# Attention inner schedule: start point of the maxima pass, a deferred and grouped schedule for the value-weighting matmuls, and the matching shifts on ScalarE, VectorE and TensorE

A Trainium2 kernel in raw Bass, reviewed for correctness before it was run.

## The reference

~~~python
import numpy as np
import jax
import jax.numpy as jnp
def _softmax(x, axis=-1):
    return jax.nn.softmax(x, axis=axis)
def _gelu(x):
    return jax.nn.gelu(x, approximate=True)
def _silu(x):
    return jax.nn.silu(x)
def _sigmoid(x):
    return jax.nn.sigmoid(x)
def _layernorm(x, axis=-1, eps=1e-05):
    m = jnp.mean(x, axis=axis, keepdims=True)
    v = jnp.var(x, axis=axis, keepdims=True)
    return (x - m) / jnp.sqrt(v + eps)
def _scatter_add(tgt, idx, src, axis=0):
    return tgt.at[idx].add(src)
def _segment_sum(src, seg, n):
    return jax.ops.segment_sum(src, seg, n)
kernel_name = 'mk_macaron_d1_jaxref_r8_251d3d'
def setup_inputs(seed: int=0):
    np.random.seed(seed)
    _w = jnp.asarray
    def _L0_attn_setup():
        import jax, jax.numpy as jnp
        import numpy as np
        B, T, C, H = (2, 256, 128, 16)
        R = 32
        LORA_SCALE = 0.5
        HD = C // H
        def lora_linear(x, w, b, la, lb):
            return x @ w.T + b + LORA_SCALE * (x @ la.T @ lb.T)
        key = jax.random.key(seed)
        ks = jax.random.split(key, 8)
        std = 0.02
        return {'x': jax.random.normal(ks[0], (B, T, C), jnp.float32), 'w_attn': jax.random.normal(ks[1], (3 * C, C), jnp.float32) * std, 'b_attn': jnp.zeros((3 * C,), jnp.float32), 'la_attn': jax.random.normal(ks[2], (R, C), jnp.float32) * std, 'lb_attn': jax.random.normal(ks[3], (3 * C, R), jnp.float32) * std, 'w_proj': jax.random.normal(ks[4], (C, C), jnp.float32) * std, 'b_proj': jnp.zeros((C,), jnp.float32), 'la_proj': jax.random.normal(ks[5], (R, C), jnp.float32) * std, 'lb_proj': jax.random.normal(ks[6], (C, R), jnp.float32) * std}
    _L0_attn_in = _L0_attn_setup()
    def _L0_ffn_setup():
        import jax, jax.numpy as jnp
        import numpy as np
        NUM_EXPERTS = 8
        IN_FEATURES = 128
        HIDDEN_FEATURES = 512
        GATE_DIM = 16
        EPS = 0.0001
        key = jax.random.key(seed)
        ks = jax.random.split(key, 7)
        hidden_states = jax.random.normal(ks[0], (1, 256, IN_FEATURES), dtype=jnp.float32)
        wg_red = jax.random.normal(ks[1], (GATE_DIM, IN_FEATURES), dtype=jnp.float32) * 0.02
        wg = jax.random.normal(ks[2], (NUM_EXPERTS, GATE_DIM), dtype=jnp.float32)
        w1 = jax.random.uniform(ks[3], (NUM_EXPERTS, IN_FEATURES, HIDDEN_FEATURES), dtype=jnp.float32)
        b1 = jax.random.uniform(ks[4], (NUM_EXPERTS, HIDDEN_FEATURES), dtype=jnp.float32)
        w2 = jax.random.uniform(ks[5], (NUM_EXPERTS, HIDDEN_FEATURES, IN_FEATURES), dtype=jnp.float32)
        b2 = jax.random.uniform(ks[6], (NUM_EXPERTS, IN_FEATURES), dtype=jnp.float32)
        return {'hidden_states': hidden_states, 'wg_red': wg_red, 'wg': wg, 'w1': w1, 'b1': b1, 'w2': w2, 'b2': b2}
    _L0_ffn_in = _L0_ffn_setup()
    _d = {'L0_attn_x': _L0_attn_in['x'], 'L0_attn_w_attn': _L0_attn_in['w_attn'], 'L0_attn_b_attn': _L0_attn_in['b_attn'], 'L0_attn_la_attn': _L0_attn_in['la_attn'], 'L0_attn_lb_attn': _L0_attn_in['lb_attn'], 'L0_attn_w_proj': _L0_attn_in['w_proj'], 'L0_attn_b_proj': _L0_attn_in['b_proj'], 'L0_attn_la_proj': _L0_attn_in['la_proj'], 'L0_attn_lb_proj': _L0_attn_in['lb_proj'], 'L0_ffn_wg_red': _L0_ffn_in['wg_red'], 'L0_ffn_wg': _L0_ffn_in['wg'], 'L0_ffn_w1': _L0_ffn_in['w1'], 'L0_ffn_b1': _L0_ffn_in['b1'], 'L0_ffn_w2': _L0_ffn_in['w2'], 'L0_ffn_b2': _L0_ffn_in['b2']}
    _x0 = _d['L0_attn_x']
    _d['L0_attn_x'] = jax.random.normal(jax.random.fold_in(jax.random.key(seed), 1), (4, 1024, 128), dtype=_x0.dtype)
    del _x0
    return _d
def reference(L0_attn_x, L0_attn_w_attn, L0_attn_b_attn, L0_attn_la_attn, L0_attn_lb_attn, L0_attn_w_proj, L0_attn_b_proj, L0_attn_la_proj, L0_attn_lb_proj, L0_ffn_wg_red, L0_ffn_wg, L0_ffn_w1, L0_ffn_b1, L0_ffn_w2, L0_ffn_b2):
    def _L0_attn_ref(x, w_attn, b_attn, la_attn, lb_attn, w_proj, b_proj, la_proj, lb_proj):
        import jax, jax.numpy as jnp
        import numpy as np
        B, T, C, H = (2, 256, 128, 16)
        R = 32
        LORA_SCALE = 0.5
        HD = C // H
        def lora_linear(x, w, b, la, lb):
            return x @ w.T + b + LORA_SCALE * (x @ la.T @ lb.T)
        Bsz, Tlen, Cdim = x.shape
        qkv = lora_linear(x, w_attn, b_attn, la_attn, lb_attn)
        q, k, v = jnp.split(qkv, 3, axis=2)
        rs = lambda t: t.reshape(Bsz, Tlen, H, HD).transpose(0, 2, 1, 3)
        q, k, v = (rs(q), rs(k), rs(v))
        att = jnp.einsum('bhqd,bhkd->bhqk', q, k) * (1.0 / np.sqrt(HD))
        causal = jnp.tril(jnp.ones((Tlen, Tlen), dtype=bool))
        att = jnp.where(causal[None, None], att, -jnp.inf)
        att = jax.nn.softmax(att, axis=-1)
        y = jnp.einsum('bhqk,bhkd->bhqd', att, v)
        y = y.transpose(0, 2, 1, 3).reshape(Bsz, Tlen, Cdim)
        return lora_linear(y, w_proj, b_proj, la_proj, lb_proj)
    def _L0_ffn_ref(hidden_states, wg_red, wg, w1, b1, w2, b2):
        import jax, jax.numpy as jnp
        import numpy as np
        NUM_EXPERTS = 8
        IN_FEATURES = 128
        HIDDEN_FEATURES = 512
        GATE_DIM = 16
        EPS = 0.0001
        b, t, c = hidden_states.shape
        x = hidden_states.reshape(-1, c)
        xr = x @ wg_red.T
        wg_unit = wg / jnp.maximum(jnp.linalg.norm(wg, axis=1, keepdims=True), EPS)
        logits = xr @ wg_unit.T
        gates = jax.nn.softmax(logits, axis=1)
        indices_s = jnp.argmax(gates, axis=1)
        scores = jnp.max(gates, axis=1)
        E = wg.shape[0]
        out = jnp.zeros_like(x)
        for e in range(E):
            mask = (indices_s == e).astype(x.dtype)[:, None]
            h = jax.nn.gelu(x @ w1[e] + b1[e], approximate=False)
            out = out + mask * (h @ w2[e] + b2[e])
        out = out * scores[:, None]
        return out.reshape(b, t, c)
    x = L0_attn_x
    x = x + 0.5 * _L0_ffn_ref(_layernorm(x, axis=-1), L0_ffn_wg_red, L0_ffn_wg, L0_ffn_w1, L0_ffn_b1, L0_ffn_w2, L0_ffn_b2)
    x = x + _L0_attn_ref(_layernorm(x, axis=-1), L0_attn_w_attn, L0_attn_b_attn, L0_attn_la_attn, L0_attn_lb_attn, L0_attn_w_proj, L0_attn_b_proj, L0_attn_la_proj, L0_attn_lb_proj)
    x = x + 0.5 * _L0_ffn_ref(_layernorm(x, axis=-1), L0_ffn_wg_red, L0_ffn_wg, L0_ffn_w1, L0_ffn_b1, L0_ffn_w2, L0_ffn_b2)
    return x
_drawn_inputs = setup_inputs
def setup_inputs(seed=0):
    import zlib
    import numpy as np
    out = dict(_drawn_inputs(seed))
    spreads = {'L0_attn_b_attn': (0.0, 0.8), 'L0_attn_b_proj': (0.0, 1.657)}
    factors = {'L0_attn_w_attn': 8.0,
     'L0_attn_la_attn': 8.0,
     'L0_attn_lb_attn': 8.0,
     'L0_attn_w_proj': 8.0,
     'L0_attn_la_proj': 8.0,
     'L0_attn_lb_proj': 8.0,
     'L0_ffn_b1': 4.024,
     'L0_ffn_b2': 22.454}
    for name, (base, spread) in spreads.items():
        noise = np.random.default_rng([zlib.crc32(name.encode()), seed]).standard_normal(out[name].shape)
        drawn = base * np.exp(spread * noise) if base else spread * noise
        out[name] = jnp.asarray(drawn.astype(out[name].dtype))
    for name, factor in factors.items():
        out[name] = (out[name] * factor).astype(out[name].dtype)
    return out
~~~

## The kernel before

This version deadlocked:

~~~text
DeadlockException: Deadlock detected!
simulate(): machine quiescent with 23 timeline(s) still parked — deadlock:
  core 0 I-11359: parked on SemWait { wait: SyncWait { sync_type: semaphore, id: 180, ant_name: Some("nm_done"), wait_mode: sem_ge_reg, wait_value: None, wait_reg: Some("SP_tmp_276") }, receive_overhead_ns: 0 }
  core 0 I-11384: parked on SemWait { wait: SyncWait { sync_type: semaphore, id: 177, ant_name: Some("max_free"), wait_mode: sem_ge_reg, wait_value: None, wait_reg: Some("Pool_tmp_800") }, receive_overhead_ns: 8 }
  core 0 I-2534: parked on SemWait { wait: SyncWait { sync_type: semaphore, id: 176, ant_name: Some("max_mul"), wait_mode: sem_ge_imm, wait_value: Some(102), wait_reg: None }, receive_overhead_ns: 7 }
  core 0 I-2537: parked on DeviceAcquire { device: Engine { engine: DVE, component: WAIT_STAGE }, role: OTHER, parts: DeviceParts { mask: 65535, mode: 0 } }
  core 0 I-4811: parked on SemWait { wait: SyncWait { sync_type: semaphore, id: 188, ant_name: Some("prob_free"), wait_mode: sem_ge_reg, wait_value: None, wait_reg: Some("Activation_tmp_4808") }, receive_overhead_ns: 8 }
  core 0 I-4813: parked on DeviceAcquire { device: Engine { engine: Activation, component: WAIT_STAGE }, role: OTHER, parts: DeviceParts { mask: 65535, mode: 0 } }
  core 0 I-7452: parked on DeviceAcquire { device: Engine { engine: PE, component: WAIT_STAGE }, role: OTHER, parts: DeviceParts { mask: 65535, mode: 0 } }
[cut]
~~~

Parts that the change does not touch are left out, as marked.

~~~python
from contextlib import ExitStack
import concourse.bass as bass
from concourse import mybir
P = 128
ALU = mybir.AluOpType
ACT = mybir.ActivationFunctionType
F32 = mybir.dt.float32
BF16 = mybir.dt.bfloat16
I32 = mybir.dt.int32
U32 = mybir.dt.uint32
AX_X = mybir.AxisListType.X
LN_EPS = 1e-5
NORM_EPS = 1e-4
LORA_SCALE = 0.5
BRANCH = 0.5
STAGE = 3
LOWEST = -3.0e38
HEADS = 16
G4 = 4
DMA = 16
Q_PARTS = (0, 0, 0, 1, 1, 1, 2)
K_PARTS = (0, 1, 2, 0, 1, 2, 0)
STACK_RUNS = 3
def macaron_kernel(nc, x, w_attn, b_attn, la_attn, lb_attn, w_proj, b_proj, la_proj, lb_proj,
                   wg_red, wg, w1, b1, w2, b2, out):
    B, T, C = x.shape
    N = B * T
    NT = N // P
    NG = NT // G4
    E, _, F = w1.shape
    FK = F // P
    GD = wg.shape[1]
    R = la_attn.shape[0]
    NS = NT + E - 1
    HD = C // HEADS
    SCALE = float(HD) ** -0.5
    QUADS = HEADS // 4
    QT = T // P
    CW = 512
    NCH = T // CW
    DIAG = CW // P
    SR = len(Q_PARTS) * HD
    KR = SR + 3
    STEPS = [(c, j) for c in range(NCH) for j in range(DIAG * (c + 1))]
    NSTEP = len(STEPS)
    CHUNKS = [(i, kc, pr, hh) for i in range(QT) for kc in range(i // DIAG + 1) for pr in range(2) for hh in range(2)]
    NP1 = len(CHUNKS)
    TURN_AT = 4
    MAX_START = 2
    MAX_ITEMS = NP1 + 1
    NQ = B * QUADS
    PRING = 3
    assert C == P and NSTEP % PRING == 0 and NT % 8 == 0
    assert NP1 % (N // CW - NCH) == 0 and MAX_START % 2 == 0 and DIAG % 2 == 0
    def diag(t):
        c, j = STEPS[t]
        return j >= DIAG * c
    def width(t):
        c, j = STEPS[t]
        return CW - P * max(0, j - DIAG * c)
    def max_plan():
        work, load = [0], [0]
        for i, kc, _, _ in CHUNKS:
            work.append(work[-1] + min(512, (i + 1) * P - kc * 512) + P // 2)
        plan = [None] * NSTEP
        start = 0
        for k in range(0, NSTEP, 2):
            t = (MAX_START + k) % NSTEP
            load.append(load[-1] + width(t) + width(t + 1))
        for k in range(0, NSTEP, 2):
            t = (MAX_START + k) % NSTEP
            end = min(range(NP1 + 1), key=lambda n: abs(work[n] * load[-1] - load[k // 2 + 1] * work[-1]))
            cut = [start + (end - start) * j // 6 for j in range(7)]
            places = [(2 if t >= MAX_START else 1, range(cut[j], cut[j + 1])) for j in range(6)]
            plan[t], plan[t + 1] = places[:2], places[2:]
            start = end
        return plan
    MAX_PLAN = max_plan()
    EARLY = max(r.stop for places in MAX_PLAN for ahead, r in places if ahead == 2)
    NDIAG = sum(diag(t) for t in range(NSTEP))
    with ExitStack() as ctx:
        def sb(name, shape, dt):
            return ctx.enter_context(nc.sbuf_tensor(name, shape, dt))
        def sem(name):
            return ctx.enter_context(nc.semaphore(name))
        def dram(name, shape, dt):
            return nc.dram_tensor(name, shape, dt, kind="Internal").ap()
        ps = ctx.enter_context(nc.psum_tensor("ps", [P, 8, 512], F32))
        x_sb = sb("x_sb", [P, NT, C], F32)
        z_sb = sb("z_sb", [P, NT, C], F32)
        zT = sb("zT", [P, N], F32)
        w1_sb = sb("w1_sb", [P, E, F], F32)
        w2_sb = sb("w2_sb", [P, E, FK, C], F32)
        b1_rows = sb("b1_rows", [P, E * F], BF16)
        b2_rows = sb("b2_rows", [P, E * C], BF16)
        w_all = sb("w_all", [P, 4 * C], F32)
        wgate = sb("wgate", [P, E], F32)
        b_qkv = sb("b_qkv", [P, 3], F32)
        bv_all = sb("bv_all", [P, C], F32)
        bp_all = sb("bp_all", [P, C], F32)
        ident = sb("ident", [P, P], F32)
        ones_bf = sb("ones_bf", [P, P], BF16)
        before = sb("before", [P, P], BF16)
        causal = sb("causal", [P, 512], F32)
        rev = sb("rev", [P, E], F32)
        minus_half = sb("minus_half", [P, NT], F32)
        starts = sb("starts", [1, NS], F32)
        stats = sb("stats", [P, NT, 6], F32)
        lnw = sb("lnw", [P, 6, NT], F32)
        mean = sb("mean", [P, NT], F32)
        rstd = sb("rstd", [P, NT], F32)
        logit = sb("logit", [P, NT, E], F32)
        gtmp = sb("gtmp", [P, NT, E], F32)
        slot_of = sb("slot_of", [P, NT, E], F32)
        gexp = sb("gexp", [P, NT, E], F32)
        gmax = sb("gmax", [P, 3, NT], F32)
        score = sb("score", [P, NT], F32)
        onehot = sb("onehot", [P, NT, E], BF16)
        scanA = sb("scanA", [P, NT // 2 + NT, E], F32)
        scanB = sb("scanB", [P, NT // 2 + NT, E], F32)
        cnt_i = sb("cnt_i", [P, 2, E], I32)
        padA = sb("padA", [P, E // 2 + E], F32)
        padB = sb("padB", [P, E // 2 + E], F32)
        ebase = sb("ebase", [P, E], F32)
        pos_f = sb("pos_f", [P, NT], F32)
        pos = sb("pos", [P, NT], I32)
        ecmp = sb("ecmp", [1, NS, E - 1], F32)
        etab_f = sb("etab_f", [1, NS], F32)
        etab = sb("etab", [1, NS], I32)
        AW = 2 * (4 * 2 * T // 2) + 4 * QT * P + PRING * 4 * CW + 384
        arena = sb("arena", [P, AW], F32)
        def carve(at, words):
# ... lines 133 to 151 left out
        rf, at = carve(at, 2 * CW)
        parts, at = carve(at, 2 * 3 * CW)
        q_stk = q_stk.bitcast(BF16).rearrange("p (s r t) -> p s r t", s=4, r=2)
        k_stk = k_stk.bitcast(BF16).rearrange("p (s r t) -> p s r t", s=4, r=2)
# ... lines 156 to 158 left out
        rf = rf.rearrange("p (r n) -> p r n", r=2)
        parts = parts.bitcast(BF16).rearrange("p (b r s n) -> p b r s n", b=2, r=2, s=3)
        v_all = sb("v_all", [P, NT, C], F32)
        yraw = sb("yraw", [P, NCH, CW], F32)
        rden = sb("rden", [P, NCH, DIAG, 4], F32)
        junk = sb("junk", [P, 2, 512], BF16)
        mx = sb("mx", [P, 2, 4, QT], F32)
# ... lines 166 to 184 left out
        BF_W = E * (F + C) // P
# ... lines 186 to 197 left out
        TILE_STEPS = NS + 3
        FIRST = 8
        LAST = FIRST + 4 * ((NS - FIRST) // 4)
        def tile_steps(eng, step):
            for s in range(FIRST):
                step(s, s % 4, s // 4)
            with eng.Fori(FIRST // 4, LAST // 4) as turn:
                for r in range(4):
                    step(turn * 4 + r, r, turn)
            for s in range(LAST, TILE_STEPS):
                step(s, s % 4, s // 4)
        def runs(s, lag):
            return not isinstance(s, int) or 0 <= s - lag < NS
        def later(s, lag):
            return not isinstance(s, int) or s - lag >= 0
        def per_ring(r):
            return (NS - r + 3) // 4
# ... lines 215 to 218 left out
        CONSTS = 16
# ... lines 220 to 233 left out
        SMALL_LOADS = 9
# ... lines 235 to 251 left out
        OUT_RUN = STACK_RUNS * DMA
        NQK = N // CW
        def quads(eng, quad):
            with eng.Fori(0, B - 1) as b:
                for r in range(QUADS):
                    quad(b, r, b * QUADS + r)
            for r in range(QUADS):
                quad(B - 1, r, (B - 1) * QUADS + r)
        BATCH_STEPS = QUADS * NSTEP
        def score_steps(eng, step, head, tail):
            def at(b, g):
                q, t = divmod(g, NSTEP)
                step(b, q, b * QUADS + q, t)
            for g in range(head):
                at(0, g)
# ... lines 267 to 269 left out
            for g in range(head, BATCH_STEPS + tail):
                at(B - 1, g)
        def real(u):
            return not isinstance(u, int) or 0 <= u < NQ
        def first(u):
            return isinstance(u, int) and u == 0
        def chunk_item(u, n):
            return n if first(u) else u * MAX_ITEMS + (n - 1 + (n >= TURN_AT))
        def turn_item(u):
            return (u + 1) * MAX_ITEMS + (TURN_AT - 1 if real(u + 1) else -1)
        def chunk_bank(u, r, n):
            return 5 + (n if first(u) else r * MAX_ITEMS + n - 1 + (n >= TURN_AT)) % 2
        def turn_bank(u, r):
            return 5 + ((r + 1) * MAX_ITEMS + (TURN_AT if real(u + 1) else 0) - 1) % 2
        PV_BANK = (4, 7)
        def stored(eng, n):
# ... lines 286 to 288 left out
        def attention_sp(sp):
            rows = stack_d.rearrange("w h (d k) n -> w (h d) k n", d=HD)
            def store(n):
                for w in range(2):
                    sp.wait_ge(parts_done, n * 2 + (w + 1))
                    cols = slice(n * CW, (n + 1) * CW)
                    for k0, blocks, src in (((0, 3, parts[:, n % 2, w, 0:1, :].broadcast_to([P, 3, CW])),
                                             (3, 3, parts[:, n % 2, w, 1:2, :].broadcast_to([P, 3, CW])),
                                             (6, 1, parts[:, n % 2, w, 2:3, :])),
                                            ((0, 3, parts[:, n % 2, w, :, :]), (3, 3, parts[:, n % 2, w, :, :]), (6, 1, parts[:, n % 2, w, 0:1, :])))[w]:
                        sp.dma_start(rows[w, :, k0:k0 + blocks, cols], src).then_inc(qk_out[n % 2][w], DMA)
            def load_stack(b, r, u):
# ... lines 301 to 305 left out
            def pass_maxima(r, u):
                sp.wait_ge(nm_done, u + 1)
                if not isinstance(u, int) or u > 0:
                    sp.wait_ge(nm_in, u * 2 * DMA)
                sp.dma_start(nm_d.rearrange("s m q -> m s q"), nm_parts[:]).then_inc(nm_out, DMA)
# ... lines 311 to 324 left out
            def quad(b, r, u):
                if real(u + 2):
                    load_stack(b + (r + 2) // QUADS, (r + 2) % QUADS, u + 2)
                if real(u + 1):
                    pass_maxima((r + 1) % QUADS, u + 1)
            quads(sp, quad)
        def attention_pool(pool):
# ... lines 332 to 342 left out
            def split_maxima(u):
                pool.wait_ge(max_free, turn_item(u) + 3)
                if not first(u):
                    pool.wait_ge(nm_out, u * DMA)
                pool.sem_inc(passed_pool, 1)
                pool.tensor_copy(nm_parts[:, 0, :], nm[:, 0, :]).then_inc(nm_pool, 1)
                pool.wait_ge(nm_pool, u * 3 + 1)
                pool.tensor_tensor(nm[:, 1, :], nm[:, 0, :], nm_parts[:, 0, :], ALU.subtract).then_inc(nm_pool, 1)
                pool.wait_ge(nm_pool, u * 3 + 2)
                pool.sem_inc(passed_pool, 1)
                pool.tensor_copy(nm_parts[:, 1, :], nm[:, 1, :]).then_inc(nm_pool, 1)
                pool.wait_ge(nm_pool, u * 3 + 3)
                pool.tensor_tensor(nm_parts[:, 2, :], nm[:, 1, :], nm_parts[:, 1, :], ALU.subtract).then_inc(nm_done, 1)
            split_maxima(0)
            def quad(b, r, u):
                if real(u + 1):
                    values(b + (r + 1) // QUADS, (r + 1) % QUADS, u + 1)
                for t in range(NSTEP):
                    if t == MAX_START and real(u + 1):
                        split_maxima(u + 1)
                    if diag(t):
                        for g in range(2):
                            pool.wait_ge(exp_done[g], u * NSTEP + (t + 1))
                            pool.sem_inc(passed_pool, 1)
                            tri = prob[:, t % PRING, g, :, 0:P]
                            pool.affine_select(out=tri, in_=tri, compare_op=ALU.is_ge, fill=0.0, base=0,
                                               pattern=[[0, 2], [1, P]], channel_multiplier=-1).then_inc(causal_done, 1)
            quads(pool, quad)
        def attention_act(act):
            act.wait_ge(small_in, SMALL_LOADS * DMA)
            for n in range(NQK):
                for w in range(2):
                    act.wait_ge(qk_put, n * 2 + (w + 1))
                    if n > 0:
                        act.wait_ge(rest_got, n * 2 + (w - 1))
                    act.activation(vf[:, w, :], ps[:, 2 + w, :], ACT.Identity, bias=b_qkv[:, w:w + 1]).then_inc(v32_got, 1)
                    act.wait_ge(v32_got, n * 2 + (w + 1))
                    if n > 1:
                        act.wait_ge(qk_out[n % 2][w], n // 2 * OUT_RUN)
                    act.copy(parts[:, n % 2, w, 0, :], vf[:, w, :]).then_inc(hi_got, 1)
                for w in range(2):
                    act.wait_ge(rest_got, n * 2 + (w + 1))
                    act.copy(parts[:, n % 2, w, 1, :], rf[:, w, :]).then_inc(mid_got, 1)
            stored(act, NQK)
            def take_sums(u, c):
                act.wait_ge(prob_free, u * NSTEP + (PRING + (DIAG, NSTEP)[c]))
                act.copy(yraw[:, c, :], ps[:, PV_BANK[c], :]).then_inc(sums_got, 1)
            def step(b, q, u, t):
                n = width(t)
                if real(u):
                    for g in range(2):
                        act.wait_ge(score_mul[g], u * NSTEP + (t + 1))
                        act.wait_ge(prob_free, u * NSTEP + (t + 1))
                        act.activation(prob[:, t % PRING, g, :, 0:n], ps[:, 2 * g:2 * g + 2, 0:n], ACT.Exp,
                                       scale=SCALE).then_inc(exp_done[g], 1)
                if t == 0 and real(u - 1):
                    take_sums(u - 1, 1)
                if t == DIAG and real(u):
                    take_sums(u, 0)
            score_steps(act, step, 2, 2)
            for g in range(NG):
                act.wait_ge(yt_put, g + 1)
                act.copy(zT[:, g * 512:(g + 1) * 512], ps[:, g % 2, :]).then_inc(yt_got, 1)
        def prepare_attention(v, put, own):
            v.wait_ge(wt_put, 1)
            put(v.tensor_copy(w_all[:], ps[:, 6, :]))
            v.tensor_copy(lbT[:], ps[0:R, 7, :]).then_inc(wt_got, 1)
            v.wait_ge(wt_put, 2)
            own()
            v.scalar_tensor_tensor(out=w_all[:], in0=ps[:, 6, :], scalar=LORA_SCALE, in1=w_all[:],
                                   op0=ALU.mult, op1=ALU.add).then_inc(wt_got, 1)
        def attention_dve(v, moments):
            for g in range(NG):
                v.wait_ge(v_mul, g + 1)
                v.tensor_tensor(v_all[:, G4 * g:G4 * (g + 1), :], ps[:, 4 + g % 2, :].rearrange("p (a c) -> p a c", a=G4),
                                bv_all[:].unsqueeze(1).broadcast_to([P, G4, C]), ALU.add).then_inc(v_got, 1)
            def qk_rest(n):
                for w in range(2):
                    v.wait_ge(hi_got, n * 2 + (w + 1))
                    if n > 0:
                        v.wait_ge(parts_done, n * 2 + (w - 1))
                    v.tensor_tensor(rf[:, w, :], vf[:, w, :], parts[:, n % 2, w, 0, :], ALU.subtract).then_inc(rest_got, 1)
            def qk_low(n):
                for w in range(2):
                    v.wait_ge(mid_got, n * 2 + (w + 1))
                    v.tensor_tensor(parts[:, n % 2, w, 2, :], rf[:, w, :], parts[:, n % 2, w, 1, :], ALU.subtract).then_inc(parts_done, 1)
            def join_maxima(u, r):
                v.wait_ge(max_free, chunk_item(u, NP1 - 1) + 3)
                both = mx[:, r % 2, :, DIAG:]
                v.tensor_tensor(both, both, mx0[:, :, DIAG:], ALU.max).then_inc(max_done, 1)
            def negate_maxima(u, r):
                if not first(u):
                    v.wait_ge(nm_done, u)
                v.wait_ge(max_mul, turn_item(u) + 1)
                v.tensor_scalar(nm[:, 0, :], ps[0:4 * QT, turn_bank(u, r), 0:P], -1.0, None, ALU.mult).then_inc(max_free, 1)
            def maxima(u, r, chunks):
                for n in chunks:
                    if n == TURN_AT and not first(u):
                        negate_maxima(u - 1, r - 1)
                    i, kc, pr, hh = CHUNKS[n]
                    keys = min(512, (i + 1) * P - kc * 512)
                    item = chunk_item(u, n)
                    v.wait_ge(max_mul, item + 1)
                    bank = ps[:, chunk_bank(u, r, n), 0:keys]
                    h = 2 * pr + hh
                    if kc == i // DIAG:
                        v.wait_ge(max_free, item + 1)
                        v.sem_inc(passed, 1)
                        v.tensor_tensor_reduce(out=junk[:, n % 2, 0:keys], in0=bank, in1=causal[:, 512 - keys:512], scale=1.0,
                                               scalar=LOWEST, op0=ALU.add, op1=ALU.max,
                                               accum_out=mx[:, r % 2, h, i:i + 1]).then_inc(max_free, 1)
                    else:
                        v.tensor_reduce(mx0[:, h, i:i + 1], bank, AX_X, ALU.max).then_inc(max_free, 1)
            def divide(b, q, u, c):
                r = q % QUADS
                v.wait_ge(turned, u * NCH + (c + 1))
                sums = ps[:, PV_BANK[c], :].rearrange("p (a h d) -> p a h d", a=DIAG, h=4)
                v.reciprocal(rden[:, c], sums[:, :, :, HD]).then_inc(rden_done, 1)
                v.wait_ge(rden_done, u * NCH + (c + 1))
                t0 = (b + (q - r) // QUADS) * QT + DIAG * c
                v.tensor_tensor(z_sb[:, bass.ds(t0, DIAG), r * 4 * HD:(r + 1) * 4 * HD].rearrange("p a (h d) -> p a h d", h=4),
                                sums[:, :, :, 0:HD], rden[:, c].unsqueeze(3).broadcast_to([P, DIAG, 4, HD]), ALU.mult).then_inc(pv_free[c], 1)
            for n in range(NCH):
                qk_rest(n)
                qk_low(n)
            per = NP1 // (NQK - NCH)
            for n in range(NCH, NQK):
                qk_rest(n)
                at = (n - NCH) * per
                maxima(0, 0, range(at, at + per // 2))
                qk_low(n)
                maxima(0, 0, range(at + per // 2, at + per))
            join_maxima(0, 0)
            maxima(1, 1, range(EARLY))
            def step(b, q, u, t):
                if t == MAX_START and real(u + 1) and not real(u + 2):
                    negate_maxima(u + 1, q + 1)
                for ahead, chunks in MAX_PLAN[t]:
                    if real(u + ahead):
                        maxima(u + ahead, q + ahead, chunks)
                        if NP1 - 1 in chunks:
                            join_maxima(u + ahead, q + ahead)
                if t == 2 and real(u - 1):
                    divide(b, q - 1, u - 1, 1)
                if t == DIAG + 2 and real(u):
                    divide(b, q, u, 0)
            score_steps(v, step, 4, 4)
            for g in range(NG):
                v.wait_ge(proj_mul, g + 1)
                xg = x_sb[:, G4 * g:G4 * (g + 1), :]
                v.tensor_tensor(xg, ps[:, 2 + g % 2, :].rearrange("p (a c) -> p a c", a=G4), xg, ALU.add).then_inc(proj_sum, 1)
                v.wait_ge(proj_sum, g + 1)
                v.tensor_tensor(xg, xg, bp_all[:].unsqueeze(1).broadcast_to([P, G4, C]), ALU.add).then_inc(att_added, 1)
                if g % 2:
                    v.wait_ge(att_added, g + 1)
                    moments(g // 2)
        def attention_pe_weights(pe):
            pe.wait_ge(small_in, SMALL_LOADS * DMA)
            pe.wait_ge(y_got, NS)
            for j in range(3):
                pe.transpose(ps[:, 6, j * P:(j + 1) * P], wattn_in[:, j, :], ident[:])
                pe.transpose(ps[0:R, 7, j * P:(j + 1) * P], lb_in[:, j, :], ident[:])
            pe.transpose(ps[:, 6, 3 * P:4 * P], wproj_in[:], ident[:])
            pe.transpose(ps[0:R, 7, 3 * P:4 * P], lbp_in[:], ident[:]).then_inc(wt_put, 1)
            pe.wait_ge(wt_got, 1)
            pe.matmul(ps[:, 6, 0:3 * C], la_in[:], lbT[:, 0:3 * C], start=True, stop=True)
            pe.matmul(ps[:, 6, 3 * C:], lap_in[:], lbT[:, 3 * C:], start=True, stop=True).then_inc(wt_put, 1)
        def attention_pe(pe):
            pe.wait_ge(wt_got, 2)
            pe.sem_inc(quad_free, 4)
            pe.sem_inc(max_free, 2)
            for c in range(NCH):
                pe.sem_inc(pv_free[c], 1)
            pe.sem_inc(prob_free, PRING)
            pe.wait_ge(zt_got, 2 * NG)
            for g in range(NG):
                if g >= 2:
                    pe.wait_ge(v_got, g - 1)
                for a in range(G4):
                    t = G4 * g + a
                    mm = pe.matmul(ps[:, 4 + g % 2, a * C:(a + 1) * C], zT[:, t * P:(t + 1) * P], w_all[:, 2 * C:3 * C], start=True, stop=True)
                mm.then_inc(v_mul, 1)
            def project(n):
                for w in range(2):
                    if n > 0:
                        pe.wait_ge(v32_got, n * 2 + (w - 1))
                    pe.matmul(ps[:, 2 + w, :], w_all[:, w * C:(w + 1) * C], zT[:, n * CW:(n + 1) * CW], start=True, stop=True).then_inc(qk_put, 1)
            def turn_maxima(u, r):
                pe.wait_ge(max_done, u + 1)
                pe.wait_ge(max_free, turn_item(u) + 1)
                pe.transpose(ps[0:4 * QT, turn_bank(u, r), 0:P], mx[:, r % 2, :, :].rearrange("p h i -> p (h i)"),
                             ident[:]).then_inc(max_mul, 1)
            def max_scores(u, r, chunks):
                for n in chunks:
                    if n == TURN_AT and not first(u):
                        turn_maxima(u - 1, r - 1)
                    i, kc, pr, hh = CHUNKS[n]
                    keys = min(512, (i + 1) * P - kc * 512)
                    rows = slice(64 * hh, 64 * hh + SR)
                    pe.wait_ge(max_free, chunk_item(u, n) + 1)
                    pe.matmul(ps[:, chunk_bank(u, r, n), 0:keys], q_stk[rows, r % QUADS, pr, i * P:(i + 1) * P],
                              k_stk[rows, r % QUADS, pr, kc * 512:kc * 512 + keys], start=True, stop=True).then_inc(max_mul, 1)
            def scores(u, r, t, g):
                c, j = STEPS[t]
                n = width(t)
                if t == 0 and g == 0:
                    pe.wait_ge(nm_in, (u + 1) * 2 * DMA)
                if not (isinstance(u, int) and u == 0 and t == 0):
                    pe.wait_ge(exp_done[g], u * NSTEP + t)
                for hh in range(2):
                    rows = slice(64 * hh, 64 * hh + KR)
                    mm = pe.matmul(ps[:, 2 * g + hh, 0:n], k_stk[rows, r, g, j * P:(j + 1) * P],
                                   q_stk[rows, r, g, (c + 1) * CW - n:(c + 1) * CW], start=True, stop=True)
                mm.then_inc(score_mul[g], 1)
            def weigh(u, r, t):
                c, j = STEPS[t]
                n = width(t)
                for g in range(2):
                    pe.wait_ge(exp_done[g], u * NSTEP + (t + 1))
                if diag(t):
                    d = sum(diag(s) for s in range(t + 1))
                    pe.wait_ge(causal_done, u * 2 * NDIAG + 2 * d)
                if t == 0:
                    pe.wait_ge(vaug_in, u + 1)
                if j == 0:
                    pe.wait_ge(pv_free[c], u + 1)
                for h in range(4):
                    mm = pe.matmul(ps[32 * h:32 * h + 32, PV_BANK[c], CW - n:CW], v_aug[:, r, j, h, :],
                                   prob[:, t % PRING, h // 2, h % 2, 0:n], start=(j == 0), stop=(j == DIAG * (c + 1) - 1))
                mm.then_inc(prob_free, 1)
            def turn_out(u, c):
                pe.wait_ge(sums_got, u * NCH + (c + 1))
                for a in range(DIAG):
                    mm = pe.transpose(ps[:, PV_BANK[c], a * P:(a + 1) * P], yraw[:, c, a * P:(a + 1) * P], ident[:])
                    if c == NCH - 1 and a == 0:
                        mm.then_inc(quad_free, 1)
                mm.then_inc(turned, 1)
            per = NP1 // (NQK - NCH)
            for n in range(NQK):
                project(n)
                if n == NCH:
                    pe.wait_ge(v_got, NG)
                    pe.wait_ge(stack_in[0], 4 * DMA)
                if n >= NCH:
                    max_scores(0, 0, range((n - NCH) * per, (n - NCH + 1) * per))
            pe.wait_ge(v32_got, 2 * NQK)
            pe.wait_ge(stack_in[1], 4 * DMA)
            max_scores(1, 1, range(EARLY))
            for g in range(2):
                scores(0, 0, 0, g)
            def step(b, q, u, t):
                nq, nt = divmod(q * NSTEP + t + 1, NSTEP)
                nu = u + (nq - q)
                if t == MAX_START and real(u + 2):
                    pe.wait_ge(stack_in[(q + 2) % QUADS], (b + ((q + 2) // QUADS + 1)) * 4 * DMA)
                def some_max(place):
                    ahead, chunks = MAX_PLAN[t][place]
                    if real(u + ahead):
                        max_scores(u + ahead, q + ahead, chunks)
                if t == MAX_START and real(u + 1) and not real(u + 2):
                    turn_maxima(u + 1, q + 1)
                for g in range(2):
                    if real(nu):
                        scores(nu, nq % QUADS, nt, g)
                    some_max(g)
                if t % 2:
                    for late in (1, 0):
                        if real(u):
                            weigh(u, q % QUADS, t - late)
                        some_max(3 - late)
                if t == 1 and real(u - 1):
                    turn_out(u - 1, 1)
                if t == DIAG + 1 and real(u):
                    turn_out(u, 0)
            score_steps(pe, step, 2, 2)
            def proj(g):
                pe.wait_ge(yt_got, g + 1)
                if g >= 2:
                    pe.wait_ge(proj_sum, g - 1)
                for a in range(G4):
                    t = G4 * g + a
                    mm = pe.matmul(ps[:, 2 + g % 2, a * C:(a + 1) * C], zT[:, t * P:(t + 1) * P], w_all[:, 3 * C:], start=True, stop=True)
                mm.then_inc(proj_mul, 1)
            for c in range(NCH):
                pe.wait_ge(pv_free[c], NQ + 1)
            for g in range(NG):
                if g >= 2:
                    pe.wait_ge(yt_got, g - 1)
                for a in range(G4):
                    mm = pe.transpose(ps[:, g % 2, a * P:(a + 1) * P], z_sb[:, G4 * g + a, :], ident[:])
                mm.then_inc(yt_put, 1)
                if g >= 1:
                    proj(g - 1)
            proj(NG - 1)
        def transposes(pe, n):
            for g in range(NG):
                pe.wait_ge(z_ready, NG * n + g + 1)
                if g >= 2:
                    pe.wait_ge(zt_got, NG * n + g - 1)
                for a in range(G4):
                    mm = pe.transpose(ps[:, g % 2, a * P:(a + 1) * P], z_sb[:, G4 * g + a, :], ident[:])
                mm.then_inc(zt_put, 1)
                yield g
        def take_transposes(act, n):
            for g in range(NG):
                act.wait_ge(zt_put, NG * n + g + 1)
                act.copy(zT[:, g * 512:(g + 1) * 512], ps[:, g % 2, :]).then_inc(zt_got, 1)
        @block.sync
        def _(sp):
            sp.dma_start(x_sb[:, 0:8, :], x_dram[:, 0:8, :]).then_inc(x_in[0], DMA)
            sp.dma_start(wg_in[:], wg).then_inc(gate_in, DMA)
            sp.dma_start(wgred_in[:], wg_red).then_inc(gate_in, DMA)
            for g in range(1, 4):
                sp.dma_start(x_sb[:, 8 * g:8 * g + 8, :], x_dram[:, 8 * g:8 * g + 8, :]).then_inc(x_in[g], DMA)
            sp.dma_start(bias_in[:, 0:BW1], b1.rearrange("e f -> (e f)").rearrange("(p n) -> p n", p=P)).then_inc(bias_i, DMA)
            sp.dma_start(bias_in[:, BW1:BF_W], b2.rearrange("e f -> (e f)").rearrange("(p n) -> p n", p=P)).then_inc(bias_i, DMA)
            sp.wait_ge(zeros_done, 1)
            sp.dma_start(slots.rearrange("(j p) c -> p j c", p=P), gath[:, 0:1, :].broadcast_to([P, NS, C])).then_inc(slots_clear, DMA)
            sp.dma_start(w1_sb[:], w1.rearrange("e c f -> c e f")).then_inc(w1_in, DMA)
            sp.dma_start(w2_sb[:], w2.rearrange("e (k p) c -> p e k c", p=P)).then_inc(w2_in, DMA)
            sp.wait_ge(bias_split, 1)
            for k in range(3):
                sp.dma_start(bias_d[k, 0:E * F].rearrange("(p n) -> p n", p=P), bias_parts[:, k, 0:BW1]).then_inc(bias_out, DMA)
                sp.dma_start(bias_d[k, E * F:].rearrange("(p n) -> p n", p=P), bias_parts[:, k, BW1:BF_W]).then_inc(bias_out, DMA)
            sp.wait_ge(bias_out, 6 * DMA)
            sp.wait_ge(consts, CONSTS)
            sp.dma_start(b1_rows[0:3, :], bias_d[:, 0:E * F]).then_inc(bias_back, DMA)
            sp.dma_start(b2_rows[0:3, :], bias_d[:, E * F:]).then_inc(bias_back, DMA)
# ... lines 671 to 680 left out
            def moe(f):
                def step(s, r, turn):
                    if not runs(s, 0):
                        return
                    if later(s, 4):
                        sp.wait_ge(xt_put, s + (f * NS - 3))
                    sp.dma_start(xin[:, r, :], slots[bass.ds(s * P, P), :]).then_inc(slot_in[r], DMA)
                sp.wait_ge(scattered, (f + 1) * NT * DMA)
                tile_steps(sp, step)
            moe(0)
            if STAGE >= 2:
# ... lines 692 to 753 left out
        def _(v):
# ... lines 755 to 808 left out
            def route(f):
# ... lines 810 to 829 left out
                H = NT // 2
# ... lines 831 to 841 left out
                SH = P.bit_length() - 1
# ... lines 843 to 871 left out
            def experts(f):
                base = f * NS
                def step(s, r, turn):
                    if runs(s, 0):
                        v.wait_ge(xt_put, s + (base + 1))
# ... lines 877 to 879 left out
                    if runs(s, 2):
# ... lines 881 to 883 left out
                        v.tensor_copy(hT[:, r % 2, :, :], ps[:, 4 + r % 2, :].rearrange("p (k c) -> p k c", k=FK)).then_inc(ht_got, 1)
                tile_steps(v, step)
                if f == 0:
                    prepare_attention(v, put, own)
# ... lines 888 to 912 left out
        def _(act):
# ... lines 914 to 916 left out
            def experts(f):
                base = f * NS
                def step(s, r, turn):
                    if runs(s, 1):
                        act.wait_ge(up_done, s + base)
# ... lines 922 to 924 left out
                    if runs(s, 3):
                        act.wait_ge(down_done, s + (base - 2))
                        q = (r - 3) % 4
                        full = turn if r == 3 else turn - 1
                        if not isinstance(full, int) or full > 0:
                            act.wait_ge(y_out[q], (full + f * per_ring(q)) * DMA)
                        act.copy(yr[:, q, :], ps[:, 6 + (r - 3) % 2, 0:C]).then_inc(y_got, 1)
                        act.wait_ge(y_got, s + (base - 2))
                        act.dma_start(yslots[bass.ds((s - 3) * P, P), :], yr[:, q, :]).then_inc(y_out[q], DMA)
                tile_steps(act, step)
            take_transposes(act, 0)
            gate(0)
# ... lines 937 to 945 left out
        def _(pe):
# ... lines 947 to 967 left out
            def experts(f):
                base = f * NS
                pe.wait_ge(etab_done, f + 1)
                if f == 0:
                    pe.wait_ge(w1_in, DMA)
                    pe.wait_ge(w2_in, DMA)
                    pe.wait_ge(bias_back, 2 * DMA)
                def step(s, r, turn):
                    if runs(s, 0):
                        pe.wait_ge(slot_in[r], (turn + (f * per_ring(r) + 1)) * DMA)
# ... lines 978 to 997 left out
                    if runs(s, 3):
# ... lines 999 to 1006 left out
                        pe.matmul(ps[:, b, 0:C], ones_bf[:], b2_rows[:, bass.ds(e * C, C)], start=False, stop=True).then_inc(down_done, 1)
                tile_steps(pe, step)
            prepare()
            gate(0, 0)
# ... lines 1011 to 1019 left out
_INS = ['L0_attn_x', 'L0_attn_w_attn', 'L0_attn_b_attn', 'L0_attn_la_attn', 'L0_attn_lb_attn', 'L0_attn_w_proj',
        'L0_attn_b_proj', 'L0_attn_la_proj', 'L0_attn_lb_proj', 'L0_ffn_wg_red', 'L0_ffn_wg', 'L0_ffn_w1',
        'L0_ffn_b1', 'L0_ffn_w2', 'L0_ffn_b2']
def kernel(**inputs):
# ... lines 1024 to 1029 left out
    for name in _INS:
        a = _np.ascontiguousarray(inputs[name])
        arrays[f"in_{name}_dram"] = a
        args.append(nc.dram_tensor(f"in_{name}_dram", a.shape, _mybir.dt.from_np(a.dtype), kind="ExternalInput").ap())
    shape = inputs["L0_attn_x"].shape
    args.append(nc.dram_tensor("out_0_dram", shape, _mybir.dt.float32, kind="ExternalOutput").ap())
# ... lines 1036 to 1039 left out
~~~

## The change

The maxima pass for the quad two ahead now starts at step 4. By then all the masked steps of the first query chunk have been issued, so GpSimd's split of the maxima no longer sits between masks that TensorE needs. Apart from groups 5, 6 and 7, each value-weighting matmul group now runs two steps after its scores. Three unmasked groups (5, 6, 7) are issued together at step 7. The copies of the sums, their transposes and the divides each move one step later, and TensorE's loop peel grows from 2 to 3.

~~~diff
--- before.py
+++ after.py
@@ -44,10 +44,11 @@
     STEPS = [(c, j) for c in range(NCH) for j in range(DIAG * (c + 1))]
     NSTEP = len(STEPS)
     CHUNKS = [(i, kc, pr, hh) for i in range(QT) for kc in range(i // DIAG + 1) for pr in range(2) for hh in range(2)]
     NP1 = len(CHUNKS)
+    BURST = 7
     TURN_AT = 4
-    MAX_START = 2
+    MAX_START = 4
     MAX_ITEMS = NP1 + 1
     NQ = B * QUADS
     PRING = 3
     assert C == P and NSTEP % PRING == 0 and NT % 8 == 0
@@ -71,12 +72,15 @@
             t = (MAX_START + k) % NSTEP
             end = min(range(NP1 + 1), key=lambda n: abs(work[n] * load[-1] - load[k // 2 + 1] * work[-1]))
             cut = [start + (end - start) * j // 6 for j in range(7)]
             places = [(2 if t >= MAX_START else 1, range(cut[j], cut[j + 1])) for j in range(6)]
-            plan[t], plan[t + 1] = places[:2], places[2:]
+            plan[t], plan[t + 1] = places[:3], places[3:]
             start = end
         return plan
     MAX_PLAN = max_plan()
+    WEIGH = [[t - 1] for t in range(NSTEP)]
+    for t, steps in zip(range(BURST - 1, BURST + 2), ([], [BURST - 2, BURST - 1, BURST], [])):
+        WEIGH[t] = steps
     EARLY = max(r.stop for places in MAX_PLAN for ahead, r in places if ahead == 2)
     NDIAG = sum(diag(t) for t in range(NSTEP))
     with ExitStack() as ctx:
         def sb(name, shape, dt):
@@ -394,11 +398,11 @@
                         act.wait_ge(score_mul[g], u * NSTEP + (t + 1))
                         act.wait_ge(prob_free, u * NSTEP + (t + 1))
                         act.activation(prob[:, t % PRING, g, :, 0:n], ps[:, 2 * g:2 * g + 2, 0:n], ACT.Exp,
                                        scale=SCALE).then_inc(exp_done[g], 1)
-                if t == 0 and real(u - 1):
+                if t == 1 and real(u - 1):
                     take_sums(u - 1, 1)
-                if t == DIAG and real(u):
+                if t == DIAG + 1 and real(u):
                     take_sums(u, 0)
             score_steps(act, step, 2, 2)
             for g in range(NG):
                 act.wait_ge(yt_put, g + 1)
@@ -481,11 +485,11 @@
                     if real(u + ahead):
                         maxima(u + ahead, q + ahead, chunks)
                         if NP1 - 1 in chunks:
                             join_maxima(u + ahead, q + ahead)
-                if t == 2 and real(u - 1):
+                if t == 3 and real(u - 1):
                     divide(b, q - 1, u - 1, 1)
-                if t == DIAG + 2 and real(u):
+                if t == DIAG + 3 and real(u):
                     divide(b, q, u, 0)
             score_steps(v, step, 4, 4)
             for g in range(NG):
                 v.wait_ge(proj_mul, g + 1)
@@ -594,28 +598,31 @@
                 nq, nt = divmod(q * NSTEP + t + 1, NSTEP)
                 nu = u + (nq - q)
                 if t == MAX_START and real(u + 2):
                     pe.wait_ge(stack_in[(q + 2) % QUADS], (b + ((q + 2) // QUADS + 1)) * 4 * DMA)
-                def some_max(place):
+                def some_max(place, part=0, parts=1):
                     ahead, chunks = MAX_PLAN[t][place]
+                    n = len(chunks)
                     if real(u + ahead):
-                        max_scores(u + ahead, q + ahead, chunks)
+                        max_scores(u + ahead, q + ahead, chunks[n * part // parts:n * (part + 1) // parts])
                 if t == MAX_START and real(u + 1) and not real(u + 2):
                     turn_maxima(u + 1, q + 1)
                 for g in range(2):
                     if real(nu):
                         scores(nu, nq % QUADS, nt, g)
                     some_max(g)
-                if t % 2:
-                    for late in (1, 0):
-                        if real(u):
-                            weigh(u, q % QUADS, t - late)
-                        some_max(3 - late)
-                if t == 1 and real(u - 1):
+                if not WEIGH[t]:
+                    some_max(2)
+                for k, wt in enumerate(WEIGH[t]):
+                    wu = u - (wt < 0)
+                    if real(wu):
+                        weigh(wu, (q - (wt < 0)) % QUADS, wt % NSTEP)
+                    some_max(2, k, len(WEIGH[t]))
+                if t == 2 and real(u - 1):
                     turn_out(u - 1, 1)
-                if t == DIAG + 1 and real(u):
+                if t == DIAG + 2 and real(u):
                     turn_out(u, 0)
-            score_steps(pe, step, 2, 2)
+            score_steps(pe, step, 3, 3)
             def proj(g):
                 pe.wait_ge(yt_got, g + 1)
                 if g >= 2:
                     pe.wait_ge(proj_sum, g - 1)
~~~

## The check

The check is the build for the chip, then a run in the instruction-level simulator with its race detector on. The run must end, and the outputs must be finite and agree with the reference within bounds. The ways it can end:

A. it passes
B. a data race: two accesses to the same memory (SBUF, PSUM or DRAM) that nothing orders, a PSUM bank conflict among them
C. a semaphore race: a wait that different increments can meet, or an increment or clear that is not ordered with a wait and can change what the wait sees
D. deadlock or hang: instructions wait on each other for ever, whether the build finds the cycle, the simulator stops, or the run times out
E. NaN or inf turns up in an output or on the way
F. wrong values: finite, but they differ from the reference by more than the check allows
G. a read of memory that was never written or still holds another tile's data, or an access out of bounds
H. the build refuses the kernel: no space, an operand or instruction that the hardware rules do not allow, or a check of the builder such as low-precision accumulation
I. the chip stops the program with an error

## The review, before the run

Sizes: NCH=2, DIAG=4, NSTEP=12, NP1=48, MAX_ITEMS=49, NQ=16. Masked steps are 0–3 and 8–11.

**The old deadlock.** With `MAX_START = 2` the first pair held 7 chunks, cut 0,1,2,3,4,5,7. Chunk `TURN_AT` = 4 was then the third place of step 3, behind `weigh(2)`. `weigh(2)` needs the mask of step 2, which GpSimd issues after `split_maxima(u+1)`, which needs that very turn.

With `MAX_START = 4` the pair (4,5) carries 1024 of 4608 load, so `end` is 14 and the cuts are 0,2,4,7,9,11,14. Chunk 4 opens `plan[4][2]`, behind `weigh(3)`. GpSimd masks steps 0–3 before its split at t=4. The next mask TensorE needs is step 8, in `weigh(8)` at step 9. The cycle is gone.

**Prob ring (least trusted).** exp(t) needs weigh(t-3), and scores(t+1) at step t needs exp(t). `WEIGH` is [-1],[0],[1],[2],[3],[4],[],[5,6,7],[],[8],[9],[10].
- Step 6: scores(7) needs exp(6), so weigh(3), issued at step 4.
- Step 7: scores(8) needs exp(7), so weigh(4), issued at step 5.
- Steps 8, 9, 10: need weigh 5, 6, 7, all issued at step 7.
- Step 11 needs weigh(8) from step 9. The next step 0 needs weigh(9) from step 10.

Every demand is met by earlier TensorE program order. Slots agree across quads because NSTEP % 3 = 0.

**Sums, transpose, divide.**
- `take_sums(u,0)` follows exp(5) and waits for weigh(3), issued at step 4. `turn_out(u,0)` ends step 6, and the divide comes at VectorE step 7.
- `take_sums(u-1,1)` follows exp(u,1) and waits for the previous weigh(11), issued at step 0. `turn_out` comes at step 2 and the divide at step 3.
- weigh(4) waits on `pv_free[1]` at step 5.
- When VectorE reaches the divide at t=3 or t=7 it has consumed that step's chunks, so TensorE is already past the transposes.
- The counts u*NCH + c+1 on `sums_got`, `turned` and `rden_done` still rise in issue order.

**Banks 4 and 7, yraw.** The chain is weigh → `prob_free` → copy → `sums_got` → transpose → `turned` → divide → `pv_free` → weigh. It also orders reuse of `yraw`. `turn_out(u,0)` writes bank 4 while the open group is in bank 7. `turn_out(u-1,1)` writes bank 7 before weigh(4) opens it.

**Maxima order and banks 5/6.** Chunk ends are 14, 25, 34, 37, 45, 48, so EARLY = 37. Both engines visit three places per step. The slices `chunks[n * part // parts:n * (part + 1) // parts]` cover each range; at step 7 [23,25) becomes 0+1+1. Chunk 47 is in `plan[3][2]`, so the join precedes the turn at step 4. Items alternate banks, and `max_free` lets TensorE lead by two.

**Last quad.** At u=14, t=4, TensorE, VectorE and GpSimd all take the special turn for 15. `turn_item(15)` = 783 follows chunk item 782.

**Peels.** TensorE with 3 keeps u=0 an integer through t=2, and its tail g=48..50 runs weigh(15,11) and `turn_out(15,1)`. ScalarE's 2 covers t=1, and VectorE's 4 covers t=3. Inside the loop, t=0 occurs only for q=1..4, so u-1 is never negative.

**Stacks and v_aug.** `quad_free` still fires in `turn_out(u,1)`, after every score and weigh of that quad. The wait on `stack_in` moves with MAX_START and precedes the first chunk of u+2. The bodies of `load_stack` and `values` are not shown, but a four-slot ring with `quad_free` starting at 4 leaves ample slack.

**End of attention.** `pv_free[c]` reaches 17 = NQ+1 for both chunks. Banks 0–3 are free because weigh(15,11) waited for the last exp.

**Numerics and initialisation.** Operands, widths, start/stop flags and accumulation order within each chunk are unchanged.

**Build.** `u - (wt < 0)` subtracts a bool from a register expression, which should act as 0 or 1. The asserts hold.

The remaining risk is in unshown lines and in code the earlier stall kept from running.

A 0.86, B 0.03, C 0.02, D 0.05, E 0.005, F 0.015, G 0.005, H 0.01, I 0.005

Forecast: A

## The result

The version passed the check.

## Why

**The old cycle, as the log pins it.** With `MAX_START = 2` the pair (2,3) carries 384 of 4608 load. It gets seven chunks with cuts 0,1,2,3,4,5,7, so chunk `TURN_AT` = 4 sits in `plan[3][2]`.

Code order at u=0:
- TensorE, step 3: `weigh(2)` stands before that chunk, and so before the turn of quad 1.
- GpSimd, t=2: `split_maxima(1)` stands before the mask of step 2.
- VectorE, step 3: `negate_maxima(1)` stands before chunk 4.

`weigh(2)` waits for `causal_done` 6. Step 2's masks stand behind the split. The split waits for `max_free` at 101 + 3 = 104, which the negate gives. The negate waits for `max_mul` at 102, which the turn gives.

The log shows `max_mul` parked at `wait_value: Some(102)`. No chunk item has that count: for quad 2, chunks 3 and 4 need 101 and 103. The printed log shows GpSimd on `max_free` but not its value. It shows TensorE only at WAIT_STAGE, so its wait on `causal_done` comes from the code.

**Now.** The pair (4,5) has cuts 0,2,4,7,9,11,14, so chunk 4 opens `plan[4][2]`, behind `weigh(3)`. GpSimd masks steps 0–3 before its split at t=4. The next masked step is 8, first needed by `weigh(8)` at TensorE's step 9.

**Prob ring.** `act.wait_ge(prob_free, u * NSTEP + (t + 1))` means exp(t) needs weigh(t-3). At step 7, scores(8) needs exp(7), hence weigh(4), issued at step 5. At step 8, scores(9) needs weigh(5), issued in the group at step 7. The group of three equals `PRING`. One step later, scores(9) would stand before weigh(5) on TensorE and wait for it through ScalarE: a deadlock (not run).

**Loop peel.** `turn_out(u - 1, 1)` now runs at t=2, and `score_steps(pe, step, 3, 3)` keeps u=0 an integer there, so `real(u - 1)` is false. The tail reaches the t=2 that turns out quad 15. With 2 and 2, a register u would pass `real`. Assuming the omitted loop body covers t=2 of q=0, the first trip would then transpose a `yraw` not yet written and raise `turned` and `quad_free` early (not run).

**Transposes against divides.** `turn_out(u,0)` ends step 6 and the divide comes at VectorE's t=7. Step 6 issues chunks 14–18 before the transposes, and `max_free` lets TensorE lead by two. A divide at t=5 would park VectorE while TensorE waits for it at the third of those chunks: a deadlock (not run).

**PSUM banks 4 and 7, and `yraw`.** Each pass goes weigh, `prob_free`, copy, `sums_got`, transpose, `turned`, divide, `pv_free`, weigh. When `turn_out(u,0)` rewrites bank 4, the open group is in bank 7. `turn_out(u-1,1)` rewrites bank 7 at step 2, before weigh(4) opens it at step 5.

**Chunk order.** Both engines walk three places per step. The slices `chunks[n * part // parts:n * (part + 1) // parts]` cover each range in order, so the `max_mul` and `max_free` counts still agree.

**Not settled.** By count, either half alone removes this cycle. With the old pairing and `MAX_START = 4`, chunk 4 opens step 5, after weigh(3). With the new `WEIGH` and `MAX_START = 2`, it lies in `plan[3][1]`, before weigh(2). Neither was run. The bodies of `load_stack` and `values` and the loop inside `score_steps` are left out; the pass covers them, but reading does not.

## On a chip

Whether the grouped weighing saves time is open, since nothing shown gives a time for either version. The Trainium skill's page "ScalarE: Activation LUTs" reports `exp` off by up to 165 ULP on trn2, measured over inputs in [1,2), and nothing shown says whether the simulator models that table, so the margin of the values on a chip is open too.

## The review in hindsight

The forecast was right. The deciding step was to work out the chunk cuts for both values of `MAX_START` and place chunk 4 against `weigh(2)` in the old order and `weigh(3)` in the new one, then check each demand of the prob ring against TensorE's program order.

It rebuilt the old cycle without using the strongest evidence for it: the `max_mul` wait at 102 is exactly the turn of quad 1.

One sentence is looser than the code: "When VectorE reaches the divide at t=3 or t=7 it has consumed that step's chunks, so TensorE is already past the transposes." In the last quads some of those ranges are skipped by `real(u + ahead)`, so no chunk gives that assurance. The wait on `turned` orders the pair there, and TensorE does not need VectorE for chunks it does not issue, so the conclusion stands.

The remark on "ample slack" in the stacks rests on bodies that are left out, and the review marked it so.

## What to carry to other kernels

When a schedule shift moves work between engines that run in program order, write down for each engine what stands before the signal and what stands before the wait, and look for a cycle; the parked semaphore value in a deadlock log can name the exact item. When work in a ring of n slots is delayed into a group, check every producer step against the consumers already issued before it. When a stage moves to a later step of a loop, recheck that the peeled head still covers the trips where its predecessor does not exist, and the peeled tail those that finish the last item.
